# A change to a kernel

A Trainium2 kernel in raw Bass. Each change is traced through the code before it is run; then its result is given, and at the end why.

## The inputs

From the reference program:

~~~python
kernel_name = 'mk_recurrent_d1_jaxref_r8_89405d'
_drawn_inputs = setup_inputs
def setup_inputs(seed: int=0):
    np.random.seed(seed)
    _w = jnp.asarray
    def _L0_attn_setup():
        import jax, jax.numpy as jnp
        import numpy as np
        D = 128
        H = 16
        DH = D // H
        key = jax.random.key(seed)
        ks = jax.random.split(key, 7)
        s = 0.02
        return {'z': jax.random.normal(ks[0], (8, 128, D), dtype=jnp.float32), 'ln_w': jnp.ones((D,), dtype=jnp.float32), 'ln_b': jnp.zeros((D,), dtype=jnp.float32), 'W_qkv': jax.random.normal(ks[1], (D, 3 * D), dtype=jnp.float32) * s, 'b_qkv': jnp.zeros((3 * D,), dtype=jnp.float32), 'W_proj': jax.random.normal(ks[2], (D, D), dtype=jnp.float32) * s, 'b_proj': jnp.zeros((D,), dtype=jnp.float32)}
    _L0_attn_in = _L0_attn_setup()
    def _L0_ffn_setup():
        import jax, jax.numpy as jnp
        import numpy as np
        from jax import lax
        D = 128
        H = 512
        E = 8
        TOPK = 2
        key = jax.random.key(seed)
        ks = jax.random.split(key, 7)
        s = 0.02
        return {'x': jax.random.normal(ks[0], (2, 256, D), dtype=jnp.float32), 'W1': jax.random.normal(ks[1], (E, D, H), dtype=jnp.float32) * s, 'b1': jnp.zeros((E, H), dtype=jnp.float32), 'W2': jax.random.normal(ks[2], (E, H, D), dtype=jnp.float32) * s, 'b2': jnp.zeros((E, D), dtype=jnp.float32), 'Wr': jax.random.normal(ks[3], (D, E), dtype=jnp.float32) * s, 'br': jnp.zeros((E,), dtype=jnp.float32)}
    _L0_ffn_in = _L0_ffn_setup()
    _d = {'L0_attn_z': _L0_attn_in['z'], 'L0_attn_ln_w': _L0_attn_in['ln_w'], 'L0_attn_ln_b': _L0_attn_in['ln_b'], 'L0_attn_W_qkv': _L0_attn_in['W_qkv'], 'L0_attn_b_qkv': _L0_attn_in['b_qkv'], 'L0_attn_W_proj': _L0_attn_in['W_proj'], 'L0_attn_b_proj': _L0_attn_in['b_proj'], 'L0_ffn_W1': _L0_ffn_in['W1'], 'L0_ffn_b1': _L0_ffn_in['b1'], 'L0_ffn_W2': _L0_ffn_in['W2'], 'L0_ffn_b2': _L0_ffn_in['b2'], 'L0_ffn_Wr': _L0_ffn_in['Wr'], 'L0_ffn_br': _L0_ffn_in['br']}
    _x0 = _d['L0_attn_z']
    _d['L0_attn_z'] = jax.random.normal(jax.random.fold_in(jax.random.key(seed), 1), (4, 1024, 128), dtype=_x0.dtype)
    del _x0
    return _d
def setup_inputs(seed=0):
    import zlib
    import numpy as np
    out = dict(_drawn_inputs(seed))
    spreads = {'L0_attn_ln_w': (1.0, 0.6),
     'L0_attn_ln_b': (0.0, 0.8),
     'L0_attn_b_qkv': (0.0, 0.8),
     'L0_attn_b_proj': (0.0, 0.8),
     'L0_ffn_b1': (0.0, 0.8),
     'L0_ffn_b2': (0.0, 0.1),
     'L0_ffn_br': (0.0, 0.1)}
    factors = {'L0_attn_W_qkv': 8.0, 'L0_attn_W_proj': 8.0, 'L0_ffn_W1': 2.961, 'L0_ffn_W2': 2.671}
    for name, (base, spread) in spreads.items():
        noise = np.random.default_rng([zlib.crc32(name.encode()), seed]).standard_normal(out[name].shape)
        drawn = base * np.exp(spread * noise) if base else spread * noise
        out[name] = jnp.asarray(drawn.astype(out[name].dtype))
    for name, factor in factors.items():
        out[name] = (out[name] * factor).astype(out[name].dtype)
    return out
~~~

## The kernel

This version passes the check below. Parts that the changes do not touch are left out, as marked.

~~~python
from contextlib import ExitStack
import concourse.bass as bass
from concourse import mybir
ALU = mybir.AluOpType
ACT = mybir.ActivationFunctionType
AX = mybir.AxisListType
F32 = mybir.dt.float32
F32R = mybir.dt.float32r
BF16 = mybir.dt.bfloat16
I32 = mybir.dt.int32
P = 128
TG = 512
# ... lines 13 to 18 left out
VC = 32
# ... lines 20 to 32 left out
def run_slots(slots, *plans):
    for s in slots:
        for plan, shift in plans:
            for step in plan.get(s + shift, []):
                step()
def attention_and_experts(nc, x, ln_w, ln_b, w_qkv, b_qkv, w_proj, b_proj, w1, b1, w2, b2, w_r, b_r, out):
    B, N, D = x.shape
    E, _, HID = w1.shape
    H = 16
    DH = D // H
    SCALE = float(DH) ** -0.5
    NG = B * N // TG
    HC = HID // P
    HT = E * HC
    KT = N // P
    NT = N // P
    RAW = 8
# ... lines 50 to 52 left out
    PB = H // 2
# ... lines 54 to 58 left out
    SC = HID // P - 1
    HS = E * SC
    HR = 4
    FR = 3
    WBR = 4
    assert D == P and N % TG == 0 and N // TG == 2 and HID % P == 0 and SROWS <= HALF
    x_g = x.rearrange("b (g t p) d -> (b g) p t d", p=P, t=TT)
    out_g = out.rearrange("b (g t p) d -> (b g) p t d", p=P, t=TT)
    q_dram = nc.dram_tensor("q_rows_dram", (B, D, SLOTS, N), BF16, kind="Internal").ap()
    k_dram = nc.dram_tensor("k_rows_dram", (B, D, SLOTS, N), BF16, kind="Internal").ap()
    w_dram = nc.dram_tensor("expert_w_dram", (NG, TT, E, P), F32, kind="Internal").ap()
    r_dram = nc.dram_tensor("rden_dram", (PAIRS, 2 * 2, TG), F32, kind="Internal").ap()
    m_dram = nc.dram_tensor("neg_max_dram", (PAIRS, 2, VC // NT, N), BF16, kind="Internal").ap()
    with ExitStack() as ctx:
# ... lines 73 to 86 left out
        mx = sb("neg_max_half", [P, MXR, 2, 2 * NT])
        nm = sb("neg_max_rest", [P, 2, 2, NT])
        nmp = sb("neg_max_parts", [P, 2, 2, VC // NT, NT], BF16)
# ... lines 90 to 92 left out
        w1h = fs("w1_hi", [P, E, HID], F32R)
        w1l = fs("w1_lo", [P, E, HID], F32R)
        w2h = fs("w2_hi", [P, E, SC * D], F32R)
        w2l = fs("w2_lo", [P, E, SC * D], F32R)
        w2f = fs("w2_full", [P, E, D])
# ... lines 98 to 104 left out
        xz = fs("xz", [P, TT, D])
# ... lines 106 to 109 left out
        wqkv_sb = fs("wqkv_sb", [P, 3 * D])
        wr_sb = fs("wr_sb", [P, E])
        bv_bc = fs("bv_bc", [P, D])
# ... lines 113 to 116 left out
        lg = fs("logits", [P, TT, E])
        top = fs("top8", [P, TT, 8])
        rt = fs("router", [P, 6, TT, E])
        rs = fs("router_sum", [P, 2, TT])
        wT = xnT[0:TT * E, 0:P]
        gt = qkf[:, 0, :]
        rows = acc[0:48, 0:P]
        ffn_ctx.close()
        w_raw = ffn
        v_raw = v_sb[:, KT:, :, :].rearrange("p t h r -> p (t h r)")
        att_ctx = ExitStack()
        ats = lambda name, shape, dt=F32: sb(name, shape, dt, att_ctx)
        p_sb = ats("p_ring", [P, PR, 2, 2, TG])
        wp_sb = ats("wp_sb", [P, D])
        o_sb = ats("o_sb", [P, 2, TG])
        heads = ats("heads_t", [P, NG, TG])
        rden_t = ats("rden_t", [P, 2, 2, TG])
        den = ats("den", [P, 2, 2 * 2 * TG // P])
        rden = ats("rden", [P, 2, 2 * 2 * TG // P])
        wp_last = ats("wp_last", [2 * DH, D])
        rden_last = ats("rden_last", [P, 2, 2, TT])
        msa = ats("msa", [P, 2, TT, 2 * DH])
        msaT = ats("msa_t", [2 * DH, 2, TG])
        y = ats("y", [P, NG, TG])
        x_out = ats("x_out", [P, NG, TT, D])
        att_ctx.close()
        psum = ctx.enter_context(nc.psum_tensor("psum", [P, 8 * TG], F32))
        bank = [psum[:, i * TG:(i + 1) * TG] for i in range(8)]
        b5, b6, b7 = bank[5], bank[4], bank[7]
        scores_bank = [psum[:, 2 * i * TG:(2 * i + 2) * TG] for i in range(2)]
# ... lines 147 to 154 stand in the diff
        ALL_SINGLES = [m + (hh,) for m in MAXES for hh in (1, 0)]
        SINGLES = ALL_SINGLES[EARLY:]
        def block_units(n):
            first = TRIO * (n - MAX_FROM)
            if first < 0:
                return (), ()
# ... lines 161 to 167 stand in the diff
            p, t, c, hh = SINGLES[u]
            return ((p % MXR) * 2 + c) * 2 * NT + hh * NT + t
        def max_bank(u):
            if u % TRIO == TRIO - 1:
                return bank[7]
# ... lines 173 to 179 stand in the diff
        def maxes_of(p):
            return (p + 1) * 4 * NT
        C_B1, C_B2 = 0, HT
        C_LNW, C_LNB, C_BQ, C_BK, C_BP = (HT + E + i for i in range(5))
        NROW = HT + E + 5
        BESIDE = NG - NG // B
        def col(i):
            return cols[:, i:i + 1]
        sems = {}
        def S(name):
            if name not in sems:
                sems[name] = sem("s_" + name)
            return sems[name]
        s_wbc = [sem(f"s_wbc{e}") for e in range(E)]
        def wait(eng, name, it, per, k):
            if isinstance(it, int):
                if it * per + k > 0:
                    eng.wait_ge(S(name), it * per + k)
            else:
                eng.wait_ge(S(name), it * per + k)
        def raw_slot(n):
            return n if n < RAW + RAW_V else n - RAW - RAW_V
        def raw(n):
            k = raw_slot(n)
            return w_raw[:, k, :] if k < RAW else v_raw[:, (k - RAW) * TG:(k - RAW + 1) * TG]
        def weights_lo(eng, n):
            e = n // 2
            hi, lo = ((w1h, w1l), (w2h, w2l))[n % 2]
            eng.wait_ge(S("w_hi"), n + 1)
            w = HID if n % 2 == 0 else SC * D
            eng.tensor_tensor(lo[:, e, :], raw(n)[:, 0:w], hi[:, e, :].bitcast(F32), ALU.subtract)\
# ... lines 211 to 217 left out
        def split(i):
            return i % HC < SC
        def nth(i):
            return (i // HC) * SC + min(i % HC, SC)
        def by_vector(i):
            return i % HC == 0
        def hl_done(eng, g, i):
            if i < 0:
                g, i = g - 1, i + HT
# ... lines 227 to 230 left out
            else:
                eng.wait_ge(S("hl_p"), (g * E + i // HC) * (SC - 1) + i % HC)
        def gelu_done(eng, g, i):
            if i < 0:
                g, i = g - 1, i + HT
# ... lines 236 to 241 left out
        def chunk(j):
            return (j // SC) * HC + j % SC
        block = ctx.enter_context(nc.Block())
        AHEAD = {13: 0, 14: 1, 17: 2, 22: 3}
        AHEAD_V = {15: 0, 16: 1, 20: 2, 22: 3}
        def prepare_first(pre, experts, extra=None, ahead=AHEAD):
            run_slots(range(HT), (pre(0), 0), (extra or {}, 0),
                      ({at: experts(0).get(k, []) for at, k in ahead.items()}, 0))
        def expert_phase(experts, pre, first=None, extra=None, foremost=None):
            full = range(HT)
            extra = extra or {}
            for g in range(NG):
                now = {k: steps for k, steps in experts(g).items() if g or k not in AHEAD.values()}
                plans = [(foremost or {}, g * HT)]
                plans.append((first or {}, 0) if g == 0 else (experts(g - 1), HT))
                plans.append((extra, g * HT))
                if g + 1 < NG:
                    plans.append((pre(g + 1), 0))
                plans.append((now, 0))
                run_slots(full, *plans)
            run_slots(range(LAG), (foremost or {}, NG * HT), (experts(NG - 1), HT), (extra, NG * HT))
        QP_ST = 6 * 16
        def sp_weight(sp, n):
            e, slot = n // 2, raw_slot(n)
            if slot < n:
                sp.wait_ge(S("w_lo"), slot + 1)
            dst = raw(n)
            if n % 2 == 0:
                sp.dma_start(dst, w1[e, :, :]).then_inc(S(f"w_raw{slot}"), 16)
            else:
                sp.dma_start(dst[:, 0:SC * D].rearrange("p (c d) -> p c d", c=SC),
                             w2[e, 0:SC * P, :].rearrange("(c p) d -> p c d", p=P)).then_inc(S(f"w_raw{slot}"), 16)
        def sp_load_x(sp, g):
            wait(sp, "t2", g, 1, 0)
# ... lines 276 to 281 left out
        def sp_store_qk(sp, g):
            b, half = g // 2, g % 2
            tokens = slice(half * TG, (half + 1) * TG) if isinstance(g, int) else bass.ds(half * TG, TG)
# ... lines 285 to 288 left out
            sp.dma_start(dst[:, 0:3, :], qkp[:, 0, :, :]).then_inc(S("qp_st"), 16)
            sp.dma_start(dst[:, 3:5, :], qkp[:, 0, 0:2, :]).then_inc(S("qp_st"), 16)
            sp.dma_start(dst[:, 5:6, :], qkp[:, 0, 0:1, :]).then_inc(S("qp_st"), 16)
            wait(sp, "qp", g, 2, 2)
            dst = batch(k_dram)[:, :, tokens]
            sp.dma_start(dst[:, 0:2, :], qkp[:, 1, 0:2, :]).then_inc(S("qp_st"), 16)
            sp.dma_start(dst[:, 2:4, :], qkp[:, 1, 0:2, :]).then_inc(S("qp_st"), 16)
            sp.dma_start(dst[:, 4:6, :], qkp[:, 1, 0:3:2, :]).then_inc(S("qp_st"), 16)
# ... lines 297 to 304 left out
        def sp_rows(sp, p, q_to, k_to, name):
            b, slot = p // PB, p % 2
            for hh in range(2):
                h = 2 * (p % PB) + hh
                rows = slice(HALF * hh, HALF * hh + QROWS)
                for t, to in ((q_dram, q_to[rows, slot, :]),
                              (k_dram, k_to[rows, slot, hh, :] if k_to is k_m else k_to[rows, slot, :])):
                    rows_of = t[b].rearrange("(h d) s t -> h (d s) t", d=DH)[h]
                    sp.dma_start(to, rows_of).then_inc(S(f"{name}{slot}"), 16)
        def sp_store_max(sp, p):
            sp.wait_ge(S("mT"), p + 1)
            for hh in range(2):
                sp.dma_start(m_dram[p, hh].rearrange("i (t b c) -> b (i t) c", t=NT, c=VC),
                             nmT[:, p % 2, VC * hh:VC * (hh + 1)]).then_inc(S(f"m_st{p % 2}"), 16)
        def sp_load_max(sp, p):
            slot = p % 2
            sp.wait_ge(S(f"m_st{slot}"), 32 * (p // 2 + 1))
            for hh in range(2):
                sp.dma_start(q_s[HALF * hh + QROWS:HALF * hh + SROWS, slot, :], m_dram[p, hh, 0:PARTS, :])\
                    .then_inc(S(f"m_ld{slot}"), 16)
        def sp_heads(sp, p):
            b, slot = p // PB, p % 2
            sp.wait_ge(S("oe"), p + 1)
            for hh in range(2):
                h = 2 * (p % PB) + hh
                for a in range(2):
                    at = VC * (2 * hh + a)
                    sp.dma_start(heads[DH * h:DH * (h + 1), 2 * b + a, :], o_sb[at:at + DH, slot, :])\
                        .then_inc(S(f"o_st{slot}"), 16)
            n = TG // den.shape[2]
            sp.dma_start(den[:, slot, :], o_sb[DH:P:VC, slot, :].rearrange("a (n k) -> a n k", n=n))\
                .then_inc(S(f"den{slot}"), 16)
        def sp_rden_out(sp, p):
            slot = p % 2
            sp.wait_ge(S("rd"), p + 1)
            sp.dma_start(r_dram[p].rearrange("t (n k) -> (t n) k", k=den.shape[2]), rden[:, slot, :])\
                .then_inc(S(f"r_st{slot}"), 16)
        def sp_rden_in(sp, p):
            b, slot = p // PB, p % 2
            sp.wait_ge(S(f"r_st{slot}"), 16 * (p // 2 + 1))
# ... lines 345 to 351 left out
        def sp_max_rows(sp, p):
            if p > 1:
                sp.wait_ge(S("M"), maxes_of(p - 2))
            sp_rows(sp, p, q_m, k_m, "mst")
# ... lines 356 to 360 left out
        def _(sp):
            sp_load_x(sp, 0)
            for r0, r1, src in ((0, HT, b1.rearrange("e (c p) -> (e c) p", p=P)), (HT, HT + E, b2),
                                (C_LNW, C_LNW + 1, ln_w.rearrange("(a p) -> a p", a=1)),
                                (C_LNB, C_LNB + 1, ln_b.rearrange("(a p) -> a p", a=1)),
                                (C_BQ, C_BQ + 2, b_qkv[0:2 * D].rearrange("(a p) -> a p", p=P)),
# ... lines 367 to 374 left out
                sp_weight(sp, n)
            sp.dma_start(bv_bc[:, :], b_qkv[2 * D:3 * D].partition_broadcast(P)).then_inc(S("bv"), 16)
            sp.dma_start(w2f[:, :, :], w2.rearrange("e (c p) d -> p e c d", p=P)[:, :, SC, :]).then_inc(S("w2f"), 16)
            for n in range(4, RAW + RAW_V):
                sp_weight(sp, n)
            sp_load_x(sp, 1)
            def spread_w(g, es=range(E)):
                for e in es:
                    sp_wbc(sp, g, e)
            for n in range(RAW + RAW_V, 2 * E):
                sp_weight(sp, n)
            sp_store_w(sp, 0)
            spread_w(0, range(WBR))
            sp_store_qk(sp, 0)
            spread_w(0, range(WBR, E))
            for g in range(1, NG):
                if g + 1 < NG:
                    sp_load_x(sp, g + 1)
                sp_store_w(sp, g)
                sp_store_qk(sp, g)
                if g == 1:
                    sp.wait_ge(S("ones"), 1)
                    sp.wait_ge(S("max_zero"), 6)
                    sp.wait_ge(S("qp_st"), 2 * QP_ST)
                    for p in range(2):
                        sp_max_rows(sp, p)
                for p in {2: [2], 4: [5], 6: [8]}.get(g, []):
                    sp_max_rows(sp, p)
# ... lines 403 to 417 stand in the diff
            sp.dma_start(wp_last[:, :], w_proj[D - 2 * DH:D, :]).then_inc(S("wp"), 16)
            for g in range(NG):
                sp.dma_start(x_out[:, g, :, :], x_g[g]).then_inc(S("tx"), 16)
            for n in range(BLOCKS):
                p, kt = divmod(n, KT)
                if kt == 1 and 1 <= p < PAIRS - 1:
                    sp_score_rows(sp, p + 1)
                if kt == 4 and 1 <= p < PAIRS - 1:
                    sp_load_max(sp, p + 1)
                for q in range(EARLY_PAIRS, PAIRS):
                    if n == done_block(q) and q + 2 < PAIRS:
                        sp_max_rows(sp, q + 2)
                if n in turn_at:
                    sp_store_max(sp, turn_at[n])
                if p > 0 and kt == 2:
                    sp_heads(sp, p - 1)
                if p > 0 and kt == (7 if p < PAIRS - 1 else 6):
                    sp_rden_out(sp, p - 1)
                if p > 1 and kt == 1:
                    sp_rden_in(sp, p - 2)
                if p == PAIRS - 1 and kt == 7:
                    sp_rden_in(sp, p - 1)
            for g in range(NG):
                wait(sp, "ty", 0, 0, g + 1)
                sp.dma_start(out_g[g], x_out[:, g, :, :]).then_inc(S("out"), 16)
            sp.wait_ge(S("out"), 16 * NG)
            sp.wait_ge(S("qp_st"), NG * QP_ST)
            sp.wait_ge(S("w_st"), NG * 16)
            for slot in range(2):
                sp.wait_ge(S(f"m_st{slot}"), PAIRS // 2 * 32)
                sp.wait_ge(S(f"r_st{slot}"), (PAIRS - slot) // 2 * 16)
        @block.gpsimd
        def _(pool):
            pool.memset(nwt[:, 3, :], -0.5).then_inc(S("pool"), 1)
            pool.memset(ident[:, :], 0.0).then_inc(S("pool"), 1)
            pool.memset(nmp[:, :, :, :, :], 0.0).then_inc(S("pool"), 1)
            pool.wait_ge(S("pool"), 3)
            pool.affine_select(out=ident[:, :], in_=ident[:, :], compare_op=ALU.not_equal, fill=1.0, base=0,
                               pattern=[[-1, P]], channel_multiplier=1).then_inc(S("ident"), 1)
            ch = Chain(pool, S("pool_own"))
            def pre(g):
                def rest(w):
                    def step():
                        wait(pool, ("qf", "kf")[w], g, 1, 1)
                        pool.tensor_tensor(qkf[:, w, :], qkf[:, w, :], qkp[:, w, 0, :], ALU.subtract)\
# ... lines 463 to 472 left out
            def neg_parts(p):
                slot = p % 2
# ... lines 475 to 477 left out
                r = nm[:, slot, :, :]
                part = [nmp[:, slot, :, i, :] for i in range(PARTS)]
# ... lines 480 to 507 left out
            def experts(g):
# ... lines 509 to 515 left out
                def low_h(i):
                    def step():
                        j = nth(i)
                        wait(pool, "h32", g, HS, j + 1)
                        before = chunk(j - HR) if j >= HR else chunk(j - HR + HS) - HT
                        wait(pool, "m2", g, HT, before + 1)
# ... lines 522 to 526 left out
                for i in range(HT):
# ... lines 528 to 538 left out
            def normalise_heads(b):
                last = b == B - 1
                rows = slice(0, D - 2 * DH) if last else slice(0, D)
                pool.wait_ge(S("o_st0"), 64 * (PB // 2) * (b + 1))
                pool.wait_ge(S("o_st1"), 64 * ((PB // 2) * (b + 1) - last))
                pool.wait_ge(S(f"r_ld{b}"), 32 * (PB - last))
                for a in range(2):
                    g = 2 * b + a
                    pool.tensor_tensor(heads[rows, g, :], heads[rows, g, :], rden_t[rows, b % 2, a, :], ALU.mult)\
                        .then_inc(S("hn"), 1)
            beside = {EARLY_MIN[p] + 1: [lambda p=p: neg_parts(p)] for p in range(EARLY_PAIRS)}
            for n in range(6):
                beside[4 * n + 3] = [lambda n=n: max_padding(n)]
            beside[30] = [value_ones]
            prepare_first(pre, experts, {11: [padding]})
            expert_phase(experts, pre,
                         extra=beside)
            pool.wait_ge(S("m2"), NG * HT)
            pool.wait_ge(S("acc"), NG * (E - 1))
            for p in range(EARLY_PAIRS, PAIRS):
                g = p - EARLY_PAIRS
                if g < NG:
                    pool.tensor_tensor(y[:, g, :], xh[:, g, :].bitcast(F32), xl[:, g, :].bitcast(F32),
                                       ALU.add).then_inc(S("xf"), 1)
                neg_parts(p)
                if p in (18, 25, PAIRS - 1):
                    normalise_heads((18, 25, PAIRS - 1).index(p))
            normalise_heads(B - 1)
        @block.scalar
# ... lines 568 to 579 stand in the diff
                    for t in range(TT):
                        i = act.activation(xz[:, t, :], xz[:, t, :], ACT.Identity, scale=nwt[:, 1, t:t + 1],
                                           bias=nwt[:, 5, t:t + 1])
                    i.then_inc(S("xn"), 1)
                def x_t():
                    wait(act, "t1", g, 1, 1)
                    wait(act, "xl", g, 1, 0)
                    wait(act, "lg", g, 1, 0)
                    wait(act, "w_st", g, 16, 0)
                    act.activation(xnT[:, :], b5[:, :], ACT.Copy).then_inc(S("xnT"), 1)
                    act.activation(xh[:, g, :], b5[:, :], ACT.Copy).then_inc(S("xh"), 1)
                def z_t():
                    if isinstance(g, int) and g == 0:
                        act.wait_ge(S("cols"), 1)
                    wait(act, "t2", g, 1, 1)
                    wait(act, "v", g, 1, 0)
                    act.activation(znT[:, :], b6[:, :], ACT.Identity, scale=col(C_LNW), bias=col(C_LNB))\
                        .then_inc(S("znT"), 1)
                def z_scale():
                    wait(act, "nwt", g, 2, 2)
                    wait(act, "t1", g, 1, 1)
                    for t in range(TT):
                        i = act.activation(xz[:, t, :], xz[:, t, :], ACT.Copy, scale=nwt[:, 4, t:t + 1])
                    i.then_inc(S("zn"), 1)
                def qk(w):
                    def step():
                        wait(act, ("q", "k")[w], g, 1, 1)
                        wait(act, "qp", g, 2, w - 1)
                        if w == 0 and g > 1:
                            act.wait_ge(S("gated"), g - 1)
                        bk, bias = ((b5, C_BQ), (b6, C_BK))[w]
                        act.activation(qkf[:, w, :], bk[:, :], ACT.Identity, bias=col(bias))
                        wait(act, "qp_st", g, QP_ST, 0)
                        act.activation(qkp[:, w, 0, :], bk[:, :], ACT.Identity, bias=col(bias))\
                            .then_inc(S(("qf", "kf")[w]), 1)
                    return step
                def tanh():
                    wait(act, "dlt", g, 1, 1)
                    act.activation(rt[:, 1, :, :], rt[:, 0, :, :], ACT.Tanh, scale=0.5).then_inc(S("th"), 1)
                def w_t():
# ... lines 620 to 626 stand in the diff
                        wait(act, "h", g, HT, i + 1)
                        up = bank[i % 2][:, :]
                        if not split(i):
                            wait(act, "m2", g, HT, i + 1 - 2 * HC)
                            act.activation(hf[:, (i // HC) % 2, :], up, ACT.Gelu, bias=col(C_B1 + i))\
                                .then_inc(S("hf"), 1)
                            return
                        j = nth(i)
                        before = chunk(j - HR) if j >= HR else chunk(j - HR + HS) - HT
                        wait(act, "m2", g, HT, before + 1)
                        act.activation(hh[:, (g * HS + j) % HR, :], up, ACT.Gelu, bias=col(C_B1 + i))\
                            .then_inc(S("hh"), 1)
                        hl_done(act, g, chunk(j - FR) if j >= FR else chunk(j - FR + HS) - HT)
                        act.activation(h32[:, (g * HS + j) % FR, :], up, ACT.Gelu, bias=col(C_B1 + i))\
                            .then_inc(S("h32"), 1)
                    return step
                def gate():
                    wait(act, "acc", g, E - 1, E - 1)
                    act.wait_ge(S("qp"), 2 * (g + 2))
                    act.activation(gt, ffn[:, g, :], ACT.Tanh, scale=0.5).then_inc(S("gate"), 1)
                plan = {i: [gelu(i)] for i in range(HT)}
                if g < NG - 1:
                    plan[4 * E + 6] = [gate]
# ... lines 650 to 657 stand in the diff
                    act.wait_ge(S(f"o_st{p % 2}"), 64 * (p // 2))
                    act.wait_ge(S(f"den{p % 2}"), 16 * (p // 2))
                act.activation(o_sb[:, p % 2, :], o_bank[:, :], ACT.Copy).then_inc(S("oe"), 1)
            for n in range(BLOCKS):
                p, kt = divmod(n, KT)
                for a in range(2):
                    s = 2 * n + a
                    if a == 0 and n >= PR:
                        act.wait_ge(S("PV"), n - PR + 1)
                    act.wait_ge(S("S"), s + 1)
                    act.activation(p_sb[:, n % PR, a, :, :].rearrange("p h t -> p (h t)"), scores_bank[s % 2],
                                   ACT.Exp, scale=SCALE).then_inc(S("P"), 1)
                if kt == 1 and p > 0:
                    o_copy(p - 1)
            o_copy(PAIRS - 1)
            act.activation(ffn[:, NG - 1, :], ffn[:, NG - 1, :], ACT.Silu).then_inc(S("silu"), 1)
            act.wait_ge(S("tm"), 1)
            act.activation(msaT[:, 0, :], bank[0][0:2 * DH, :], ACT.Copy).then_inc(S("tmc_a"), 1)
        @block.tensor
        def _(pe):
            pe.wait_ge(S("ident"), 1)
            pe.wait_ge(S("rows"), 6 * 16)
            pe.transpose(b7[:, 0:NROW], rows[0:NROW, :], ident[0:NROW, 0:NROW]).then_inc(S("cols_t"), 1)
            def pre(g):
                def t1():
                    wait(pe, "xn", g, 1, 1)
                    wait(pe, "wT", g, 1, 0)
                    for t in range(TT):
                        m = pe.transpose(b5[:, t * P:(t + 1) * P], xz[:, t, :], ident[:, :])
                    m.then_inc(S("t1"), 1)
                def t2():
                    wait(pe, "zn", g, 1, 1)
                    wait(pe, "vd", g, 1, 0)
                    for t in range(TT):
                        m = pe.transpose(b6[:, t * P:(t + 1) * P], xz[:, t, :], ident[:, :])
                    m.then_inc(S("t2"), 1)
                def logits():
                    wait(pe, "xh", g, 1, 1)
                    if g == 0:
                        pe.wait_ge(S("wr"), 16)
                    for t in range(TT):
                        m = pe.matmul(b5[:, t * E:(t + 1) * E], xnT[:, t * P:(t + 1) * P], wr_sb[:, :],
                                      start=True, stop=True)
                    m.then_inc(S("lg"), 1)
                def qk():
                    wait(pe, "znT", g, 1, 1)
                    wait(pe, "dlt", g, 1, 1)
                    if g == 0:
                        pe.wait_ge(S("wqkv"), 16)
                    pe.matmul(b5[:, :], wqkv_sb[:, 0:D], znT[:, :], start=True, stop=True).then_inc(S("q"), 1)
                    pe.matmul(b6[:, :], wqkv_sb[:, D:2 * D], znT[:, :], start=True, stop=True).then_inc(S("k"), 1)
                def w_t():
                    wait(pe, "w", g, 1, 1)
                    wait(pe, "qf", g, 1, 1)
                    pe.transpose(b5[0:TT * E, 0:P], rt[:, 5, :, :].rearrange("p t e -> p (t e)"), ident[:, :])\
                        .then_inc(S("wt"), 1)
                def v():
                    wait(pe, "kf", g, 1, 1)
                    for t in range(TT):
# ... lines 717 to 723 stand in the diff
                        if i == 0:
                            wait(pe, "xl", g, 1, 1)
                        if isinstance(g, int) and g == 0 and i % HC == 0:
                            n = 2 * (i // HC) + 2
                            pe.wait_ge(S("w_lo"), n)
                        gelu_done(pe, g, i - 2)
                        e, c = i // HC, i % HC
                        o = bank[i % 2][:, :]
                        ws = slice(c * P, (c + 1) * P)
                        pe.matmul(o, w1l[:, e, ws], G(xh, g), start=True, stop=False)
                        pe.matmul(o, w1h[:, e, ws], G(xh, g), start=False, stop=False)
                        pe.matmul(o, w1h[:, e, ws], G(xl, g), start=False, stop=True).then_inc(S("h"), 1)
                    return step
                def down(i):
                    def step():
                        e, c = i // HC, i % HC
                        if c == 0:
                            wait(pe, "stt", g, E, e - 1)
                        o = bank[2 + e % 2][:, :]
                        ws = slice(c * D, (c + 1) * D)
                        if not split(i):
                            wait(pe, "hf", g, E, e + 1)
                            if isinstance(g, int) and g == 0 and e == 0:
                                pe.wait_ge(S("w2f"), 16)
                            pe.matmul(o, w2f[:, e, :], hf[:, e % 2, :], start=False, stop=True).then_inc(S("m2"), 1)
                            return
                        j = nth(i)
                        at = (g * HS + j) % HR
                        wait(pe, "hh", g, HS, j + 1)
                        pe.matmul(o, w2l[:, e, ws], hh[:, at, :], start=(c == 0), stop=False)
                        pe.matmul(o, w2h[:, e, ws], hh[:, at, :], start=False, stop=False)
                        hl_done(pe, g, i)
                        pe.matmul(o, w2h[:, e, ws], hl[:, at, :], start=False, stop=False).then_inc(S("m2"), 1)
                    return step
                plan = {i: [up(i)] for i in range(HT)}
                for i in range(HT):
# ... lines 760 to 769 left out
            def max_scores(u):
# ... lines 771 to 773 left out
                if u == 0:
                    pe.wait_ge(S("R"), EARLY)
                    pe.wait_ge(S("vd"), NG)
                elif u >= TRIO and u % TRIO != 1:
                    pe.wait_ge(S("R"), EARLY + u - (1 if u % TRIO == 0 else 2))
                rows = slice(HALF * hh, HALF * hh + QROWS)
                pe.matmul(max_bank(u)[:, :], q_m[rows, p % 2, t * P:(t + 1) * P],
                          k_m[rows, p % 2, hh, c * TG:(c + 1) * TG], start=True, stop=True).then_inc(S("M"), 1)
            beside = {}
            for m in range(EARLY):
                beside.setdefault(EARLY_AT[m], []).append(lambda m=m: early_scores(m))
            prepare_first(pre, experts)
            expert_phase(experts, pre, extra=beside)
            def scores(s, singles):
                n, a = divmod(s, 2)
                p, kt = divmod(n, KT)
                slot = p % 2
                if s > 1:
                    pe.wait_ge(S("P"), s - 1)
                if (kt, a) == (0, 0):
                    pe.wait_ge(S(f"st{slot}"), 64 * (p // 2 + 1))
                    pe.wait_ge(S(f"m_ld{slot}"), 32 * (p // 2 + 1))
                for hh in range(2):
                    rows = slice(HALF * hh, HALF * hh + SROWS)
                    i = pe.matmul(scores_bank[s % 2][:, hh * TG:(hh + 1) * TG], k_s[rows, slot, kt * P:(kt + 1) * P],
                                  q_s[rows, slot, a * TG:(a + 1) * TG], start=True, stop=True)
# ... lines 800 to 802 left out
            def pv(n):
# ... lines 804 to 813 left out
                for hh in range(2):
                    for a in range(2):
                        at = VC * (2 * hh + a)
                        i = pe.matmul(o_bank[at:at + VR, :], v_sb[:, b * KT + kt, 2 * (p % PB) + hh, :],
# ... lines 818 to 832 left out
            def project(g):
                if g == 0:
                    pe.wait_ge(S("wp"), 32)
                    pe.wait_ge(S("R"), EARLY + len(SINGLES))
                wait(pe, "hn", 0, 0, g + 1)
                wait(pe, "y", 0, 0, g - 1)
                rows = slice(0, D) if g < BESIDE else slice(0, D - 2 * DH)
# ... lines 840 to 859 left out
            for n in range(BLOCKS):
                p, kt = divmod(n, KT)
                halves = block_units(n)
                at = 2 * (n - ENDS_FROM)
                scores(2 * n, halves[0])
                for step in ends.get(at, []):
# ... lines 866 to 871 left out
                for step in ends.get(at + 1, []):
# ... lines 873 to 875 left out
            for at in range(2 * (BLOCKS - ENDS_FROM), 4 * BESIDE + 1):
                for step in ends.get(at, []):
# ... lines 878 to 887 left out
        def _(dve):
            ch = Chain(dve, S("dve_own"))
            def spread(t0, t1):
                def step():
                    for t in range(t0, t1):
# ... lines 893 to 895 left out
            def pre(g):
# ... lines 897 to 963 left out
            def experts(g):
                def low_h(i):
                    def step():
                        j = nth(i)
                        wait(dve, "h32", g, HS, j + 1)
                        before = chunk(j - HR) if j >= HR else chunk(j - HR + HS) - HT
                        wait(dve, "m2", g, HT, before + 1)
# ... lines 971 to 974 left out
                def combine(e):
                    def step():
                        wait(dve, "m2", g, HT, (e + 1) * HC)
# ... lines 978 to 1001 left out
                for i in range(HT):
# ... lines 1003 to 1005 left out
            def row_max(units):
# ... lines 1007 to 1012 left out
                dve.wait_ge(S("M"), EARLY + units[-1] + 1)
                flat = mx[:, :, :, :].rearrange("p s c n -> p (s c n)")
                at = sorted(mx_at(u) for u in units)
                if len(at) == 2:
                    dve.tensor_reduce(flat[:, at[0]:at[1] + 1:at[1] - at[0]],
                                      psum[:, 5 * TG:7 * TG].rearrange("p (u t) -> p u t", u=2), AX.X, ALU.max,
                                      negate=True).then_inc(S("R"), 2)
                else:
                    dve.tensor_reduce(flat[:, at[0]:at[0] + 1], max_bank(units[0]), AX.X, ALU.max,
                                      negate=True).then_inc(S("R"), 1)
            def half_min(p):
                dve.wait_ge(S("R"), maxes_of(p))
                if p > 1:
                    dve.wait_ge(S("nmp"), p - 1)
                halves = [mx[:, p % MXR, c, :].rearrange("p (h t) -> p h t", h=2) for c in range(2)]
                dve.tensor_tensor(nm[:, p % 2, :, :], halves[0], halves[1], ALU.min).then_inc(S("mn"), 1)
            def max_turn(p):
                dve.wait_ge(S("nmp"), p + 1)
                if p > 1:
                    dve.wait_ge(S(f"m_st{p % 2}"), 32 * (p // 2))
                dve.transpose(nmT[:, p % 2, :], nmp[:, p % 2, :, :, :].rearrange("p h i t -> p (h i t)"))\
                    .then_inc(S("mT"), 1)
            def early_max(m):
                def step():
                    p, t, c, hh = ALL_SINGLES[m]
                    if p >= MXR and (t, c, hh) == (0, 0, 1):
                        dve.wait_ge(S("mn"), p - MXR + 1)
                    dve.wait_ge(S("M"), m + 1)
                    dve.tensor_reduce(mx[:, p % MXR, c, hh * NT + t:hh * NT + t + 1], early_bank[m % 2], AX.X, ALU.max,
                                      negate=True).then_inc(S("R"), 1)
                return step
            def lo(ns):
                return [lambda n=n: weights_lo(dve, n) for n in ns]
            def o_zero():
                dve.wait_ge(S("vd"), NG)
                dve.memset(o_bank[:, :], 0.0).then_inc(S("o_zero"), 1)
            beside = {(NG - 1) * HT + 2: [o_zero]}
            passes = {}
            for m in range(EARLY):
                passes.setdefault(EARLY_AT[m], []).append(early_max(m))
# ... lines 1053 to 1060 stand in the diff
                if p > 1:
                    dve.wait_ge(S(f"r_st{slot}"), 16 * (p // 2))
                dve.reciprocal(rden[:, slot, :], den[:, slot, :]).then_inc(S("rd"), 1)
            def last_head_out():
                dve.wait_ge(S("ot"), 1)
                turned = o_bank[:, :].rearrange("p (j h a r) -> p h a j r", h=2, a=2, r=VC)
                dve.reciprocal(rden_last[:, :, :, :], turned[:, :, :, :, DH]).then_inc(S("rd"), 1)
                dve.wait_ge(S("rd"), PAIRS)
                for hh in range(2):
                    i = dve.tensor_tensor(msa[:, :, :, DH * hh:DH * (hh + 1)], turned[:, hh, :, :, 0:DH],
                                          rden_last[:, hh, :, :].unsqueeze(3).broadcast_to([P, 2, TT, DH]), ALU.mult)
                i.then_inc(S("od"), 1)
            def last_copy():
                dve.wait_ge(S("tm"), 2)
                dve.tensor_copy(msaT[:, 1, :], bank[1][0:2 * DH, :]).then_inc(S("tmc"), 1)
            def sum_y(g):
                wait(dve, "tp", 0, 0, g + 1)
                wait(dve, "xf", 0, 0, g + 1)
                dve.scalar_tensor_tensor(y[:, g, :], project_bank(g)[:, :], col(C_BP), y[:, g, :],
                                         ALU.add, ALU.add).then_inc(S("y"), 1)
            def gate_y(g):
                if g < NG - 1:
                    wait(dve, "gated", 0, 0, g + 1)
                else:
                    dve.wait_ge(S("silu"), 1)
                wait(dve, "y", 0, 0, g + 1)
                dve.tensor_tensor(y[:, g, :], y[:, g, :], ffn[:, g, :], ALU.mult).then_inc(S("yg"), 1)
            def finish(g):
# ... lines 1089 to 1092 left out
                dve.scalar_tensor_tensor(dst, y_bank(g)[:, :].rearrange("p (t d) -> p t d", d=D),
# ... lines 1094 to 1100 left out
            for n in range(BLOCKS):
                halves = block_units(n)
                p, kt = divmod(n, KT)
                at = 2 * (n - ENDS_FROM)
# ... lines 1105 to 1107 left out
                if n in turn_at:
                    max_turn(turn_at[n])
                if p > 0 and kt == (6 if p < PAIRS - 1 else 5):
                    head_rden(p - 1)
                for step in ends.get(at, []):
                    step()
                row_max(halves[1])
                for step in ends.get(at + 1, []):
                    step()
            for at in range(2 * (BLOCKS - ENDS_FROM), 4 * BESIDE + 1):
                for step in ends.get(at, []):
# ... lines 1119 to 1144 left out
~~~

## The check

Each version is built for the chip and then run in the instruction-level simulator with its race detector on. The run must end, and the outputs must be finite and agree with the reference within bounds. A version can fail by a data race, a semaphore race, a deadlock, NaN or inf, wrong values, a read of memory that it has not written, or a refusal by the build. The simulator fills memory that was never written with NaN and refuses most reads of bytes that still belong to an earlier tile.

## Change 1, to the kernel above

~~~diff
--- before.py
+++ after.py
@@ -147,8 +147,8 @@
         o_bank = bank[4]
         early_bank = [bank[6], bank[7]]
         MAXES = [(p, t, c) for p in range(PAIRS) for t in range(NT) for c in range(2)]
-        EARLY_PAIRS = 10
-        EARLY = EARLY_PAIRS * 4 * NT
+        EARLY_PAIRS = 9
+        EARLY = EARLY_PAIRS * 4 * NT + 2 * NT
         BLOCKS = PAIRS * KT
         MAX_FROM = 2
         TRIO = 3
@@ -161,7 +161,7 @@
             at = [min(len(SINGLES), first + k) for k in (0, 2, 3)]
             return range(at[0], at[1]), range(at[1], at[2])
         def done_block(p):
-            return MAX_FROM + (4 * NT * (p + 1 - EARLY_PAIRS) - 1) // TRIO
+            return MAX_FROM + (4 * NT * (p + 1) - EARLY - 1) // TRIO
         min_at = {done_block(p) + 1: p for p in range(EARLY_PAIRS, PAIRS)}
         turn_at = {done_block(p) + 3: p for p in range(EARLY_PAIRS, PAIRS)}
         def mx_at(u):
@@ -173,7 +173,7 @@
             beside = u + 1 if u % TRIO == 0 else u - 1
             return bank[6 if beside < len(SINGLES) and mx_at(u) > mx_at(beside) else 5]
         ENDS_FROM = BLOCKS - 2 * KT + 3
-        EARLY_AT = [HT + 4 + (27 * m) // 40 for m in range(EARLY)]
+        EARLY_AT = [HT + 4 + (7 * m) // 10 for m in range(EARLY)]
         EARLY_DONE = [EARLY_AT[(p + 1) * 4 * NT - 1] for p in range(EARLY_PAIRS)]
         EARLY_MIN = [d + 2 for d in EARLY_DONE]
         EARLY_TURN = [d + 7 for d in EARLY_DONE]
@@ -403,15 +403,13 @@
                 spread_w(g)
                 for p in {2: [3], 3: [4], 4: [6], 5: [7], 6: [9]}.get(g, []):
                     sp_max_rows(sp, p)
-                for p in {2: [0], 3: [1], 4: [2, 3], 5: [4], 6: [5, 6], 7: [7, 8]}.get(g, []):
+                for p in {2: [0], 3: [1], 4: [2, 3], 5: [4], 6: [5, 6], 7: [7]}.get(g, []):
                     sp_store_max(sp, p)
-            sp_max_rows(sp, EARLY_PAIRS)
+            sp_max_rows(sp, EARLY_PAIRS + 1)
             for p in range(2):
                 sp_score_rows(sp, p)
                 sp_load_max(sp, p)
             sp_store_max(sp, EARLY_PAIRS - 1)
-            sp.wait_ge(S("qp_st"), NG * QP_ST)
-            sp_max_rows(sp, EARLY_PAIRS + 1)
             sp.wait_ge(S("m2"), NG * HT)
             sp.wait_ge(S("acc"), NG * (E - 1))
             sp.dma_start(wp_sb[:, :], w_proj).then_inc(S("wp"), 16)
@@ -568,12 +566,16 @@
         def _(act):
             act.wait_ge(S("cols_t"), 1)
             act.activation(cols[:, 0:NROW], b7[:, 0:NROW], ACT.Copy).then_inc(S("cols"), 1)
-            def weights_hi(n):
+            def weights_hi(n, half=None):
                 e, slot = n // 2, raw_slot(n)
                 hi = (w1h, w2h)[n % 2]
-                act.wait_ge(S(f"w_raw{slot}"), 16 if slot == n else 32)
-                w = HID if n % 2 == 0 else SC * D
-                act.activation(hi[:, e, :], raw(n)[:, 0:w], ACT.Copy).then_inc(S("w_hi"), 1)
+                w = (HID if n % 2 == 0 else SC * D)
+                at = slice(0, w) if half is None else slice(half * w // 2, (half + 1) * w // 2)
+                if half != 1:
+                    act.wait_ge(S(f"w_raw{slot}"), 16 if slot == n else 32)
+                i = act.activation(hi[:, e, at], raw(n)[:, at], ACT.Copy)
+                if half != 0:
+                    i.then_inc(S("w_hi"), 1)
             def pre(g):
                 def normalise():
                     wait(act, "nwt", g, 2, 1)
@@ -620,7 +622,7 @@
                     wait(act, "wt", g, 1, 1)
                     wait(act, "w_st", g, 16, 0)
                     act.activation(wT, b5[0:TT * E, 0:P], ACT.Copy).then_inc(S("wT"), 1)
-                return {7: [normalise], 10: [x_t], 13: [z_scale], 15: [z_t], 17: [tanh], 19: [qk(0)], 21: [qk(1)], 23: [w_t]}
+                return {7: [normalise], 10: [x_t], 13: [z_scale], 15: [z_t], 17: [tanh], 19: [qk(0)], 21: [qk(1)], 23 if g else 27: [w_t]}
             def experts(g):
                 def gelu(i):
                     def step():
@@ -650,8 +652,13 @@
                 return plan
             def hi(ns):
                 return [lambda n=n: weights_hi(n) for n in ns]
-            prepare_first(pre, experts, {9: hi(range(2)), 12: hi(range(2, 4)), 24: hi(range(4, RAW))})
-            expert_phase(experts, pre, first={2 * (n - RAW) + 5: hi([n]) for n in range(RAW, 2 * E)})
+            pieces = {}
+            for n in range(6, 2 * E):
+                at = 1 + 2 * (n - 6)
+                pieces[at] = [lambda n=n: weights_hi(n, 0)]
+                pieces[at + 1] = [lambda n=n: weights_hi(n, 1)]
+            prepare_first(pre, experts, {9: hi(range(2)), 12: hi(range(2, 4)), 24: hi(range(4, 6))})
+            expert_phase(experts, pre, first=pieces)
             def o_copy(p):
                 act.wait_ge(S("PV"), KT * (p + 1))
                 if p > 1:
@@ -717,7 +724,7 @@
                         m = pe.matmul(b6[:, t * P:(t + 1) * P], znT[:, t * P:(t + 1) * P], wqkv_sb[:, 2 * D:3 * D],
                                       start=True, stop=True)
                     m.then_inc(S("v"), 1)
-                return {9: [t1], 12: [logits], 15: [t2], 18: [qk], 21: [w_t], 25: [v]}
+                return {9: [t1], 12: [logits], 15: [t2], 18: [qk], 21 if g else 26: [w_t], 25: [v]}
             def experts(g):
                 def up(i):
                     def step():
@@ -1053,8 +1060,8 @@
             for p in range(EARLY_PAIRS):
                 beside.setdefault(EARLY_MIN[p], []).append(lambda p=p: half_min(p))
                 beside.setdefault(EARLY_TURN[p], []).append(lambda p=p: max_turn(p))
-            prepare_first(pre, experts, {12: lo(range(2)), 14: lo([2]), 17: lo([3]), 27: lo(range(4, RAW))}, AHEAD_V)
-            expert_phase(experts, pre, first={2 * (n - RAW) + 6: lo([n]) for n in range(RAW, 2 * E)}, extra=beside, foremost=passes)
+            prepare_first(pre, experts, {12: lo(range(2)), 14: lo([2]), 17: lo([3]), 27: lo([4]), 29: lo([5])}, AHEAD_V)
+            expert_phase(experts, pre, first={2 * (n - 6) + 3: lo([n]) for n in range(6, 2 * E)}, extra=beside, foremost=passes)
             def head_rden(p):
                 slot = p % 2
                 dve.wait_ge(S(f"den{slot}"), 16 * (p // 2 + 1))
~~~

### Trace

1. Hunks in order.
 - EARLY_PAIRS goes 10 to 9 and EARLY goes 320 to 304. `done_block`, hence `min_at` and `turn_at`, uses EARLY, and EARLY_AT has a new slope.
 - SP: the store of pair 8 leaves the g loop. `sp_max_rows(EARLY_PAIRS + 1)` now means pair 10. The wait `qp_st >= NG * QP_ST` and the old second `sp_max_rows` are removed.
 - ACT: `weights_hi` can run in halves (w1h, w2h, w_hi). `w_t` for g=0 moves to slot 27. Weights 6..15 are done in halves.
 - PE: `w_t` for g=0 moves to slot 26.
 - DVE: the `lo` plan is moved (w1l, w2l, w_lo).

2. Constants. B=4, N=1024, D=128, H=16 and HID=512 give NG=8, HC=4, HT=32, KT=NT=8 and PB=8. There are B*PB = 32 pairs and BLOCKS = 256. Each pair has 4*NT = 32 maxes, 1024 in all. SINGLES shrinks by EARLY: 704 before, 720 now. Blocks from MAX_FROM=2 offer 3*254 = 762 units, so all 720 are issued.

3. Do the early maxes fit the plans? The last is m=303: 32+4+2121//10 = 36+212 = 248. The full slots of `expert_phase` run to 255, so it fits. For p=8, EARLY_DONE uses index 287: 36+2009//10 = 236, with the min at 238 and the turn at 243. Both fit. The 16 maxes of pair 9 (m=288..303) read rows that `{... 6: [9]}` still loads. `half_min(9)` falls to the late part and waits `R >= maxes_of(9)` = 320. EARLY + 16 late units = 320, so the count agrees.

4. Split pair 9 in the late numbering. SINGLES[0] is ALL_SINGLES[304], which is p=9, t=4. `max_scores(0)` waits `R >= EARLY` and `row_max` waits `M >= EARLY + units[-1] + 1`, both following the new EARLY. `mx_at` depends on p, t, c and hh, so a mid-pair start gives valid columns. A two-unit reduce needs two distinct columns, which distinct units of adjacent maxes have. Nothing breaks here.

5. Weights in halves. For n=6 the pieces are at slots 1 and 2, and `lo` is at 3. For n=15 they are at 19 and 20, with `lo` at 21. Half 0 covers 0:256 and half 1 covers 256:512. For odd n, w = 384 gives 0:192 and 192:384. w_hi rises only after half 1. ACT is a strict FIFO, and half 0 is issued before it on the same engine. `lo` waits `w_hi >= n + 1`, so the order holds.
 The PE wait `w_lo >= 2*(i//HC)+2` needs 8 at i=12. `lo` 7 is at slot 5, before it. At i=28 it needs 16, and `lo` 15 is at slot 21. ACT's gelu steps interleaved up to slot 20 depend on PE `up(i)` with i <= 20, needing w_lo 12 at i=20. `lo` 11 is at DVE slot 13 and needs ACT slot 12. No cycle appears. SP reload of a raw slot waits `w_lo >= slot + 1`, and all w_lo increments are still made in order.

6. `w_t` moved for g=0. PE now does v at slot 25 and `w_t` at 26. ACT copies at 27 after `wt`. v waits on kf and does not need `w_t`. PE's next t1 waits wT for g=1, at a later slot. b5 is rewritten only after `qf`, for which `w_t` waits. The order is kept. ACT at slot 24 does `hi` 4 and 5, with no need of wT.

7. SP row loads. `sp_max_rows(10)` waits `M >= maxes_of(8)` = 288, met by the early PE maxes. Its slot is free because pair 8 is finished. Pair 11 then comes from the loop with q=9: done_block(9) = 2 + (320-305)//3 = 7, before pair 11 is needed. The store of pair 8 follows the loads of pairs 0 and 1, whose stores were made in the loop.

8. What did the removed wait protect? `q_dram` batch 3 holds groups 6 and 7, first read for pair 24 by `sp_max_rows(24)` at q=22: block 2+(736-305)//3 = 145. ACT's `wait(act, "qp_st", g, QP_ST, 0)` reaches only 7*96 at g=7. The printed lines show no wait for 768 before the kernel's end. The Trainium skill's DMA page says that two DMAs on one queue are not ordered for write then read. The stores of group 7 are very old by then, so stale data is improbable, but the printed lines show no wait for their own full count. Lines 356-360 and others are left out, so an unseen wait cannot be ruled out. This stays a possible data race.

9. Late stores against late loads on SP. `turn_at` is done_block(p)+3. For p=9 that is block 10. For p=20: 2+(672-305)//3+3 = 127, against the load of pair 20 at block 19*8+4 = 156. For p=30: 2+(992-305)//3+3 = 234, against the load at 29*8+4 = 236. For p=31: 1024-304-1 = 719, 719//3 = 239, so done_block = 241 and the turn is at 244. The load of pair 31 comes under `if kt == 4 and 1 <= p < PAIRS - 1: sp_load_max(sp, p + 1)` with p=30, kt=4: block 244. They meet in the same block.

10. Which is first inside block 244? The printed order has `sp_load_max(sp, p + 1)` above `if n in turn_at: sp_store_max(sp, turn_at[n])`. `sp_load_max(31)` waits `m_st1 >= 32 * (31//2 + 1)` = 512. Stores of odd pairs 1..29 give 15*32 = 480. The missing 32 come only from `sp_store_max(31)`, which SP issues after that wait. SP runs its own stream in order, so it stands for ever. In the old code the turn was 2+703//3+3 = 239, ahead of 244, so this cycle is new.

11. What follows from it: `m_ld1` never reaches 512. PE's `scores` for pair 31 at block 248 waits `m_ld{slot} >= 32*16`, so PE stops and ACT and DVE after it. The out stores sit behind SP's stuck wait. No schedule avoids this.

12. Weighing. The hang at SP block 244 is certain from printed lines: a wait for 512 with 480 available and the producer behind it on the same queue. The unordered read of q/k rows of batch 3 after the removed `qp_st` wait is possible. It would be met earlier if the detector flags it, but it rests partly on unseen lines. The certain fault ranks first, so a deadlock is expected, with a data race as the alternative.

Verdict before the run: it deadlocks (chance of passing: 2 in 100).

### Result

The version deadlocked.

~~~text
DeadlockException: Deadlock detected!
simulate(): machine quiescent with 12 timeline(s) still parked — deadlock:
  Core 0: SP waits for an instruction of its own.
  Core 0: SP is stuck at I-1164 (DMACopy, kernel.py:323): s_m_st1 (Sem143) is 480 and must be >= 512. SP I-1167 (DMACopy, kernel.py:317) would add 16, but comes 2 instructions after this wait, on the same engine; 1 more instruction would add to it.
  Core 0: PL is stuck at I-2291 (EventSemaphore, just before kernel.py:545): s_o_st0 (Sem154) is 960 and must be >= 1024. SP I-1176 (DMACopy, kernel.py:332) would add 16, but comes 8 instructions after I-1164, where SP is stuck; 3 more instructions would add to it.
  Core 0: DVE is stuck at I-15224 (TensorScalarPtr, kernel.py:1100): s_tt (Sem217) is 2 and must be >= 3. PE I-12292 (Matmult, kernel.py:859) would add 1, but comes 6 instructions after I-12285, where PE is stuck; 5 more instructions would add to it.
  Core 0: ACT is stuck at I-5136 (Activation, kernel.py:675): s_S (Sem152) is 496 and must be >= 497. PE I-12286 (
~~~

## Trying a fix

Steps 9 and 10 found this fault: at block 244, I-1164, the load of pair 31, needs `s_m_st1` at 512 and has 480, while the store stands behind it on SP. Step 8's missing `qp_st` order is mended too, before the loads of batch 3.

~~~diff
--- before.py
+++ after.py
@@ -411,4 +411,5 @@
                 sp_load_max(sp, p)
             sp_store_max(sp, EARLY_PAIRS - 1)
+            sp.wait_ge(S("qp_st"), NG * QP_ST)
             sp.wait_ge(S("m2"), NG * HT)
             sp.wait_ge(S("acc"), NG * (E - 1))
@@ -421,6 +422,4 @@
                 if kt == 1 and 1 <= p < PAIRS - 1:
                     sp_score_rows(sp, p + 1)
-                if kt == 4 and 1 <= p < PAIRS - 1:
-                    sp_load_max(sp, p + 1)
                 for q in range(EARLY_PAIRS, PAIRS):
                     if n == done_block(q) and q + 2 < PAIRS:
@@ -428,4 +427,6 @@
                 if n in turn_at:
                     sp_store_max(sp, turn_at[n])
+                if kt == 4 and 1 <= p < PAIRS - 1:
+                    sp_load_max(sp, p + 1)
                 if p > 0 and kt == 2:
                     sp_heads(sp, p - 1)
~~~

The store of pair 31 needs `max_turn(31)`, which DVE reaches in block 244 without scores of pair 31; its 32 counts bring `m_st1` to 512 before the load, and PE needs that load only at block 248. Pairs 29 and 30 already store before their load blocks. All stores counted by the restored `qp_st` wait are issued before it, so it cannot hang. The remaining risk is a fault in the tail or in left-out lines that the deadlock hid. Chance of passing: 82 in 100.

The patched version passed the check.

The run confirms the cure: with the store of pair 31 issued first, the block ends; no chip ran the patched version. The `qp_st` wait was not tested alone. The text above calls that order "missing", where step 8 has only a "possible data race" that rests on left-out lines. Restoring the wait, at its old place after `sp_store_max(sp, EARLY_PAIRS - 1)`, gives up the change's removal of it, a small part.

## Why change 1 failed

The rule that decides the case: an engine runs its stream in order, so a wait must not stand before the only increment that can meet it. The loop body's line order, which the change leaves alone, becomes a fault once store and load of one pair fall in one block. Before the change, pair 31's store had block 239, and its load 244, so the order of lines did not matter.

A chip would hang too (not run): by the code, SP waits on an increment that it issues only later in its own in-order stream.

The trace in hindsight. The forecast before the first run was right. Step 10 decided it, with the block numbers of step 9; the message bears out its two counts. Step 11's stall of PE at block 248 fits ACT's stop at `s_S` 496.

Step 8 rests on left-out lines. The message of the failing run names no race, although SP had gone past block 145, where pair 24 is first read. The patched version puts the `qp_st` wait back, so its pass does not settle whether the order was missing without it.

The pass supports the closures of steps 3 to 7 in the simulator.

To carry over. When a change shifts the block at which a store is scheduled, recompute store and load blocks for the last pair as well as the first. A load that waits in an earlier block than its store, on one queue, hangs whatever the line order. Where both fall in one block, read which call stands first in the loop body.
